# Opening phase reworked: transposition and store of each normalised block scheduled as its own step one block later, input loads on the scalar engine's queue, projections interleaved with the maxima

A Trainium2 kernel in raw Bass, reviewed for correctness before it was run.

## The reference

~~~python
import numpy as np
import jax
import jax.numpy as jnp
def _softmax(x, axis=-1):
    return jax.nn.softmax(x, axis=axis)
def _gelu(x):
    return jax.nn.gelu(x, approximate=True)
def _silu(x):
    return jax.nn.silu(x)
def _sigmoid(x):
    return jax.nn.sigmoid(x)
def _layernorm(x, axis=-1, eps=1e-05):
    m = jnp.mean(x, axis=axis, keepdims=True)
    v = jnp.var(x, axis=axis, keepdims=True)
    return (x - m) / jnp.sqrt(v + eps)
def _scatter_add(tgt, idx, src, axis=0):
    return tgt.at[idx].add(src)
def _segment_sum(src, seg, n):
    return jax.ops.segment_sum(src, seg, n)
kernel_name = 'mk_seq_preln_d1_jaxref_r4_1837bf'
def setup_inputs(seed: int=0):
    np.random.seed(seed)
    _w = jnp.asarray
    def _L0_attn_setup():
        import jax, jax.numpy as jnp
        import numpy as np
        MAX_WAVELENGTH = 10000.0
        NEG_INF = -1000000000.0
        def apply_rope(x):
            S, D = (x.shape[1], x.shape[-1])
            inv_freq = 1.0 / MAX_WAVELENGTH ** (jnp.arange(0, D, 2, dtype=jnp.float32) / D)
            t = jnp.arange(S, dtype=jnp.float32)[:, None] * inv_freq[None, :]
            emb = jnp.concatenate([t, t], axis=-1)
            cos = jnp.cos(emb)[None, :, None, :].astype(x.dtype)
            sin = jnp.sin(emb)[None, :, None, :].astype(x.dtype)
            x1, x2 = jnp.split(x, 2, axis=-1)
            rotated = jnp.concatenate([-x2, x1], axis=-1)
            return x * cos + rotated * sin
        key = jax.random.key(seed)
        k1, k2, k3 = jax.random.split(key, 3)
        B, S, dim = (2, 512, 256)
        x = jax.random.normal(k1, (B, S, dim), dtype=jnp.float32)
        w_qkv = jax.random.normal(k2, (dim, 3 * dim), dtype=jnp.float32) * dim ** (-0.5)
        w_proj = jax.random.normal(k3, (dim, dim), dtype=jnp.float32) * dim ** (-0.5)
        b_proj = jnp.zeros((dim,), dtype=jnp.float32)
        return {'x': x, 'w_qkv': w_qkv, 'w_proj': w_proj, 'b_proj': b_proj}
    _L0_attn_in = _L0_attn_setup()
    def _L0_ffn_setup():
        import jax, jax.numpy as jnp
        import numpy as np
        INPUT_SIZE = 256
        OUTPUT_SIZE = 256
        key = jax.random.key(seed)
        kx, kt, kp, ktn, kpn = jax.random.split(key, 5)
        x = jax.random.normal(kx, (8, 512, INPUT_SIZE), dtype=jnp.float32)
        theta = jax.random.normal(kt, (INPUT_SIZE, OUTPUT_SIZE), dtype=jnp.float32) * 0.02
        phi = jax.random.normal(kp, (INPUT_SIZE, OUTPUT_SIZE), dtype=jnp.float32) * 0.02
        theta_noise = jax.random.normal(ktn, (INPUT_SIZE, OUTPUT_SIZE), dtype=jnp.float32) * 0.01
        phi_noise = jax.random.normal(kpn, (INPUT_SIZE, OUTPUT_SIZE), dtype=jnp.float32) * 0.01
        return {'x': x, 'theta': theta, 'phi': phi, 'theta_noise': theta_noise, 'phi_noise': phi_noise}
    _L0_ffn_in = _L0_ffn_setup()
    _d = {'L0_attn_x': _L0_attn_in['x'], 'L0_attn_w_qkv': _L0_attn_in['w_qkv'], 'L0_attn_w_proj': _L0_attn_in['w_proj'], 'L0_attn_b_proj': _L0_attn_in['b_proj'], 'L0_ffn_theta': _L0_ffn_in['theta'], 'L0_ffn_phi': _L0_ffn_in['phi'], 'L0_ffn_theta_noise': _L0_ffn_in['theta_noise'], 'L0_ffn_phi_noise': _L0_ffn_in['phi_noise']}
    _x0 = _d['L0_attn_x']
    _d['L0_attn_x'] = jax.random.normal(jax.random.fold_in(jax.random.key(seed), 1), (4, 2048, 256), dtype=_x0.dtype)
    del _x0
    return _d
def reference(L0_attn_x, L0_attn_w_qkv, L0_attn_w_proj, L0_attn_b_proj, L0_ffn_theta, L0_ffn_phi, L0_ffn_theta_noise, L0_ffn_phi_noise):
    def _L0_attn_ref(x, w_qkv, w_proj, b_proj):
        import jax, jax.numpy as jnp
        import numpy as np
        MAX_WAVELENGTH = 10000.0
        NEG_INF = -1000000000.0
        def apply_rope(x):
            S, D = (x.shape[1], x.shape[-1])
            inv_freq = 1.0 / MAX_WAVELENGTH ** (jnp.arange(0, D, 2, dtype=jnp.float32) / D)
            t = jnp.arange(S, dtype=jnp.float32)[:, None] * inv_freq[None, :]
            emb = jnp.concatenate([t, t], axis=-1)
            cos = jnp.cos(emb)[None, :, None, :].astype(x.dtype)
            sin = jnp.sin(emb)[None, :, None, :].astype(x.dtype)
            x1, x2 = jnp.split(x, 2, axis=-1)
            rotated = jnp.concatenate([-x2, x1], axis=-1)
            return x * cos + rotated * sin
        B, S, dim = x.shape
        heads = 16
        head_dim = dim // heads
        scale = head_dim ** (-0.5)
        qkv = x @ w_qkv
        qkv = qkv.reshape(B, S, 3, heads, head_dim)
        Q, K, V = (qkv[:, :, 0], qkv[:, :, 1], qkv[:, :, 2])
        Q = apply_rope(Q)
        K = apply_rope(K)
        attn = jnp.einsum('bqhd,bkhd->bhqk', Q, K) * scale
        causal = jnp.tril(jnp.ones((S, S), dtype=bool))[None, None]
        attn = jnp.where(causal, attn, jnp.asarray(NEG_INF, attn.dtype))
        attn = jax.nn.softmax(attn, axis=-1)
        out = jnp.einsum('bhqk,bkhd->bqhd', attn, V).reshape(B, S, dim)
        return out @ w_proj + b_proj
    def _L0_ffn_ref(x, theta, phi, theta_noise, phi_noise):
        import jax, jax.numpy as jnp
        import numpy as np
        INPUT_SIZE = 256
        OUTPUT_SIZE = 256
        real = jnp.einsum('bti,io->bto', x, jnp.cos(theta + theta_noise))
        imag = jnp.einsum('bti,io->bto', x, jnp.sin(phi + phi_noise))
        return jnp.sqrt(real * real + imag * imag)
    x = L0_attn_x
    x = x + _L0_attn_ref(_layernorm(x, axis=-1), L0_attn_w_qkv, L0_attn_w_proj, L0_attn_b_proj)
    x = x + _L0_ffn_ref(_layernorm(x, axis=-1), L0_ffn_theta, L0_ffn_phi, L0_ffn_theta_noise, L0_ffn_phi_noise)
    return x
_drawn_inputs = setup_inputs
def setup_inputs(seed=0):
    import zlib
    import numpy as np
    out = dict(_drawn_inputs(seed))
    spreads = {'L0_attn_b_proj': (0.0, 0.1)}
    factors = {'L0_ffn_theta': 8.0, 'L0_ffn_theta_noise': 8.0}
    for name, (base, spread) in spreads.items():
        noise = np.random.default_rng([zlib.crc32(name.encode()), seed]).standard_normal(out[name].shape)
        drawn = base * np.exp(spread * noise) if base else spread * noise
        out[name] = jnp.asarray(drawn.astype(out[name].dtype))
    for name, factor in factors.items():
        out[name] = (out[name] * factor).astype(out[name].dtype)
    return out
~~~

## The kernel before

This version passed the check below.

Parts that the change does not touch are left out, as marked.

~~~python
from contextlib import ExitStack
import numpy as np
import concourse.bass as bass
from concourse import mybir
from concourse.alu_op_type import AluOpType as ALU
ACT = mybir.ActivationFunctionType
AX = mybir.AxisListType
F32 = mybir.dt.float32
BF16 = mybir.dt.bfloat16
P = 128
BATCH, SEQ, DIM, HEADS = 4, 2048, 256, 16
HD = DIM // HEADS
HG = 4
GROUPS = HEADS // HG
UNITS = BATCH * GROUPS
KT = DIM // P
SPAN = 512
SPANS = SEQ // SPAN
SUB = SPAN // P
TILES = SEQ // P
BLOCKS = BATCH * SPANS
GF = HG * HD
VW = 32
EPS = 1e-5
PARTS = 6
SPLIT_ROWS = PARTS * HD
Q_SLOTS = [(0, 3, 1), (3, 6, 2), (4, 5, 1)]
K_SLOTS = [(2, 5, 1), (1, 6, 4), (0, 1, 1)]
MAX_ROWS = P - SPLIT_ROWS
NEG = -1e30
ROPE_OPS = 12
REDUCE_OPS = 10
def share(item):
    return 1.0 if item[4] < item[2] // SUB else (item[2] % SUB + 1) / SUB
def vector_us(item):
    return 0.07 + 0.53 * share(item) if item[0] == "max" else 0.0
def project(d, c):
    return [("qkv", d, c, 0), ("qkv", d, c, 1)] + [("rope", d, c, n) for n in range(ROPE_OPS)]
def maxima(t):
    return [("max", 1, SUB * t + j, h, c) for j in range(SUB) for h in range(HG) for c in range(t + 1)]
AHEAD = [((1, 2), 0.01, 0.17), ((1, 3), 0.20, 0.25), ((2, 0), 0.48, 0.24), ((2, 1), 0.74, 0.24)]
def preparation():
    timed, now = [], 0.0
    def lay(items):
        nonlocal now
        for i in items:
# ... lines 47 to 50 left out
    for t in range(SPANS):
        chunks = maxima(t)
        trans = [("trans", 1, SUB * (t + 1) + j) for j in range(SUB)] if t + 1 < SPANS else []
        rows = [("maxrows", 1, t - 1, 0), ("maxrows", 1, t - 1, 1)] if t else []
        for n, i in enumerate(chunks):
            lay([i])
            if n in (4, 7) and rows:
                lay([rows.pop(0)])
            if trans and (n + 1 - len(chunks) // 4) * 5 > (SUB + 1 - len(trans)) * (len(chunks) * 3 // 4):
                lay([trans.pop(0)])
        lay(trans)
    for (d, c), start, length in AHEAD:
        items = project(d, c)
        for n, i in enumerate(items):
            at = start + (length * (n + 1) / len(items) if i[0] == "rope" else 0.02 * n)
            timed.append((now * at, i))
    timed += [(0.0, LATE[0]), (0.01 * now, LATE[1])]
    return sorted(((at / now * FULL, i) for at, i in timed), key=lambda p: p[0])
FULL = 1.005
LATE = [("maxrows", 0, SPANS - 1, 0), ("maxrows", 0, SPANS - 1, 1)]
ITEMS = preparation()
STEPS = [(t, j) for t in range(SPANS) for j in range(SUB * (t + 1))]
NSTEP = len(STEPS)
DIAG = SUB * SPANS
PLACES = 5
def widths(step):
    t, j = STEPS[step]
    return max(0, P * (j - SUB * t))
def spread():
    out, n = [], 0
    for s in range(NSTEP):
        for place in range(PLACES):
            reached = s + (1.0 if place == PLACES - 1 else 0.15 * (place + 1))
            here = []
            while n < len(ITEMS) and ITEMS[n][0] <= reached / NSTEP:
                here.append(ITEMS[n][1])
                n += 1
            out.append(here)
    out[-1] += [i for _, i in ITEMS[n:]]
    return out
PLAN = spread()
for _t in range(SPANS - 1):
    PLAN[PLACES * (STEPS.index((_t, SUB * (_t + 1) - 1)) + 1) + 4].append(("turn", 0, _t))
PLAN[-1].append(("turn", 0, SPANS - 1))
SEGMENT = [i for place in PLAN for i in place]
def opening():
    norm = [("stats", 0, 0)]
    for n in range(BLOCKS):
        norm += [("stats", 0, n + 1)] if n + 1 < BLOCKS else []
        norm += [("apply", 0, n)]
    norm += [("angles", 0)]
    def more(count):
        taken = norm[:count]
        del norm[:count]
        return taken
    items = more(8) + project(1, 0) + more(4) + project(1, 1) + more(8)
    items += [("trans", 1, j) for j in range(SUB)]
    rows = []
    for t, (d, c) in enumerate(((1, 2), (1, 3), (2, 0), (2, 1))):
        chunks = maxima(t)
        items += project(d, c)
        trans = [("trans", 1, SUB * (t + 1) + j) for j in range(SUB)] if t + 1 < SPANS else []
        for n, i in enumerate(chunks):
            items.append(i)
            if n in (4, 7) and rows:
                items.append(rows.pop(0))
            if n % 2:
                items += more(1)
            if trans and n >= len(chunks) - 2 * SUB and n % 2:
                items.append(trans.pop(0))
        rows = [("maxrows", 1, t, 0), ("maxrows", 1, t, 1)]
    return items + norm
FIRST_ITEMS = opening()
NO_BANK = ("rope", "stats", "apply", "angles")
DIAGONAL = [i for i in SEGMENT if i[0] == "max" and i[4] == i[2] // SUB]
X_BUFS = 3
RING = 3
def reader(item):
    if item[0] in ("max", "turn") or (item[0] == "trans" and item[2] < SUB and item[2] % 2):
        return "vector"
    return "scalar"
def readers(items):
    used = [reader(i) for i in items if i[0] not in NO_BANK]
    return {engine: used.count(engine) for engine in ("vector", "scalar")}
class Segment:
    def __init__(self, a, it, half):
        self.a, self.it, self.half = a, it, half
        self.first = isinstance(a, int) and a < 0
        if self.first:
            self.places = [FIRST_ITEMS]
            self.base = {"vector": 0, "scalar": 0}
        else:
            top = UNITS - 1 - a if isinstance(a, int) else 2
            self.places = [[i for i in place if i[1] <= top] for place in PLAN]
            start, each = readers(FIRST_ITEMS), readers(SEGMENT)
            self.base = {e: start[e] + each[e] * a for e in each}
            if isinstance(a, int) and a == UNITS - 1:
                missing = readers([i for i in SEGMENT if i[1] > 1])
                self.base = {e: self.base[e] - missing[e] for e in missing}
        self.bank, self.prior, self.number = {}, {}, {}
        last, count = {}, {"vector": 0, "scalar": 0}
        for i in (i for place in self.places for i in place):
            if i[0] in NO_BANK:
                continue
            bank = RING - 1 if i == ("turn", 0, SPANS - 1) else len(self.bank) % RING
            self.bank[i], self.prior[i] = bank, last.get(bank)
            last[bank] = i
# ... lines 158 to 168 left out
def layer_kernel(nc, x, w_qkv, w_proj, b_proj, theta, phi, theta_noise, phi_noise, cosines, sines,
# ... lines 170 to 173 left out
    with ExitStack() as ctx:
        def sb(name, shape, dt=F32):
            return ctx.enter_context(nc.sbuf_tensor(name, shape, dt))
        def sem(name):
            return ctx.enter_context(nc.semaphore(name))
# ... lines 179 to 186 left out
        banks = ctx.enter_context(nc.psum_tensor("banks", [P, 8, 512], F32))
# ... lines 188 to 203 left out
        with ExitStack() as stage:
            def sb2(name, shape, dt=F32):
                return stage.enter_context(nc.sbuf_tensor(name, shape, dt))
            def sem2(name):
                return stage.enter_context(nc.semaphore(name))
# ... lines 209 to 229 left out
            turns = sb2("turns", [P, KT * 2 * DIM])
            stats = sb2("stats", [P, SUB, 6])
            mv = sb2("mv", [P, 2, SUB, 2])
            rvar = sb2("rvar", [P, 2, SUB])
            rstd = sb2("rstd", [P, 2, SUB])
            xin = [stack[1][:, 0, n, :].bitcast(F32).rearrange("p (j d) -> p j d", j=SUB) for n in range(X_BUFS)]
            xn = probs[:, 0, :, :].rearrange("p (a s) n -> p a (s n)", a=2).rearrange("p a (j d) -> p a j d", j=SUB)
            xt = probs[:, 1, :, :].rearrange("p (a k) n -> p a k n", a=2)
            scores_bank = psum[0:4]
            scores_pair = [banks[:, 0:2, :], banks[:, 2:4, :]]
            ring = psum[4:4 + RING]
            out_bank = psum[7]
            s_xg = [sem2(f"span_input_loaded{n}") for n in range(2)]
            s_wg = [sem2(f"unit_weights_loaded{n}") for n in range(2)]
            s_ones = sem2("ones_set")
            s_vcopy = sem2("v_copied")
            s_scores = sem2("scores_ready")
            s_exp = sem2("exp_done")
            s_masked = sem2("diagonal_masked")
            s_av = sem2("values_summed")
            s_ocopy = sem2("output_copied")
            s_inv = sem2("denominators_inverted")
            s_ostore = [sem2(f"output_stored{n}") for n in range(2)]
            s_filled = {e: sem2(f"bank_filled_for_{e}") for e in ("vector", "scalar")}
            s_emptied = {e: sem2(f"bank_emptied_by_{e}") for e in ("vector", "scalar")}
            s_rope = sem2("rope_chain")
            s_msplit = sem2("maximum_split")
            N_EXP = 2 * NSTEP
            N_MSPLIT = 5 * SPANS
            N_ROPE = ROPE_OPS * SPANS
            def scratch_written(engine):
                for half in range(2):
                    engine.wait_ge(s_nout[half], 16 * (BLOCKS // 2))
            def segments(engine, run, opened=lambda: None):
                run(Segment(-1, -1, 1))
                opened()
                with engine.Fori(0, UNITS // 2 - 1) as it:
                    for half in range(2):
                        run(Segment(it * 2 + half, it, half))
                for half in range(2):
                    run(Segment(UNITS - 2 + half, UNITS // 2 - 1, half))
            def filled(engine, seg, item):
                engine.wait_ge(s_filled[reader(item)], seg.before(item) + 1)
            def emptied(engine, seg, item):
                engine.wait_ge(s_emptied[reader(item)], seg.before(item) + 1)
            def to_stack(qk, bank_bf, tile):
                return (qk[0:SPLIT_ROWS, :, :, tile * P:(tile + 1) * P].rearrange("p s h n -> p (s h) n"),
                        bank_bf[0:SPLIT_ROWS, :].rearrange("p (a n) -> p a n", n=P))
            def positive(value):
                return not isinstance(value, int) or value > 0
            def rope(pool, seg, i):
                _, d, c, n = i
                done = seg.unit(d) * N_ROPE + ROPE_OPS * c + n
                if positive(done):
                    pool.wait_ge(s_rope, done)
                if n < 4:
# ... lines 286 to 288 left out
                    if n == 0:
                        emptied(pool, seg, ("qkv", d, c, 1))
                        table = cos_t[:, c, :, :].unsqueeze(2).to_broadcast([P, 2 * SUB, HG, HD])
                        ins = nc.gpsimd.tensor_tensor(turned, source, table, ALU.mult)
                    elif n < 3:
                        own, other = [slice(e * HD // 2, (e + 1) * HD // 2) for e in (n - 1, 2 - n)]
                        table = sin_t[:, c, :, own].unsqueeze(2).to_broadcast([P, 2 * SUB, HG, HD // 2])
                        ins = nc.gpsimd.tensor_tensor(cross[:, :, :, own], source[:, :, :, other], table, ALU.mult)
                    else:
                        ins = nc.gpsimd.tensor_tensor(rotated[:, :], rotated[:, :], crossed[:, :], ALU.add)
                    ins.then_inc(s_rope, 1)
                    return
                k, s = (n - 4) // 2, n % 2
                last_use = ("trans", 1, SUB * ((c + 2) % SPANS) + SUB - 1)
                if n == 4 and (c >= 2 or d == 2):
                    filled(pool, seg, last_use)
                value = rotated[:, :].rearrange("p (s a d) -> p s a d", s=2, d=HD)[:, s, :, :]
                left = rest[:, s, :, :]
                by_slot = parts[:, c % 2, s, :, :].rearrange("p a (m d) -> p a m d", d=HD)
                first, last, step = (Q_SLOTS, K_SLOTS)[s][(0, 0, 1, 1)[k]]
                if k % 2 == 0:
                    src = (value, None, left)[k].unsqueeze(2)
                    count = len(range(first, last, step))
                    zero = zeros[:, :].unsqueeze(1).unsqueeze(1).to_broadcast([P, SUB * HG, count, HD])
                    ins = nc.gpsimd.tensor_tensor(by_slot[:, :, first:last:step, :],
                                                  src.to_broadcast([P, SUB * HG, count, HD]), zero, ALU.add)
                else:
                    dst = left if k == 1 else by_slot[:, :, (Q_SLOTS, K_SLOTS)[s][2][0], :]
                    ins = nc.gpsimd.tensor_tensor(dst, (value if k == 1 else left), by_slot[:, :, first, :], ALU.subtract)
                ins.then_inc(s_rope, 1)
            with nc.Block() as block:
                @block.sync
                def _(sp):
                    def load_weights(u, parity):
                        sp.dma_start(wg[:, parity, :, :], w_qkv[u % GROUPS]).then_inc(s_wg[parity], 16)
                    def load_span(u, c):
                        sp.dma_start(xg[:, c % 2, :, :],
                                     normed[u // GROUPS, :, :, c * SPAN:(c + 1) * SPAN]).then_inc(s_xg[c % 2], 16)
                    def constant(dst, src, semaphore):
                        sp.dma_start(dst, src).then_inc(semaphore, 16)
                    def load_block(n):
                        sp.dma_start(xin[n % X_BUFS], x_v[n]).then_inc(s_xin[n % X_BUFS], 16)
                    def store_normed(n):
                        sp.dma_start(normed[n // SPANS, :, :, bass.ds((n % SPANS) * SPAN, SPAN)],
                                     xt[:, n % 2, :, :]).then_inc(s_nout[n % 2], 16)
                    def load_late():
                        for src, dst, half in ((theta, trig_a, 0), (phi, trig_a, 1), (theta_noise, trig_b, 0),
                                               (phi_noise, trig_b, 1)):
                            constant(dst[:, :, half, :], src.rearrange("(k p) n -> p k n", p=P), s_trig_in)
                        constant(wproj[:, :, :], w_proj.rearrange("(k p) n -> p k n", p=P), s_late)
                        constant(bias[:, :], b_proj.rearrange("(a n) -> a n", a=1).to_broadcast([P, DIM]), s_late)
                    def run(seg):
                        for i in (i for place in seg.places for i in place):
                            if i[0] == "apply":
                                n = i[2]
                                if n + X_BUFS < BLOCKS:
                                    sp.wait_ge(s_xn, n + 1)
                                    load_block(n + X_BUFS)
                                sp.wait_ge(s_xte, n * 2 + 2)
                                store_normed(n)
                                if n in (1, 2):
                                    sp.wait_ge(s_nout[n - 1], 16)
                                    load_span(0, n - 1)
                                if n == SPANS - 1:
                                    load_late()
                            elif i[0] == "qkv" and i[3] == 1:
                                _, d, c, _ = i
                                if seg.first and d == 1 and c + 2 < SPANS:
                                    sp.wait_ge(s_nout[c], 32)
                                later = seg.unit(d) + (c + 2) // SPANS
                                if isinstance(later, int) and later >= UNITS:
                                    continue
                                filled(sp, seg, i)
                                if c == 2:
                                    load_weights(later, seg.parity(d + 1))
                                load_span(later, (c + 2) % SPANS)
                            elif i[0] == "turn":
                                t = i[2]
                                emptied(sp, seg, i)
                                u = seg.a
                                sp.dma_start(heads_v[(u // GROUPS) * SPANS + t, :, :, bass.ds((u % GROUPS) * GF, GF)],
                                             o_norm[:, t % 2, :, :]).then_inc(s_ostore[t % 2], 16)
                    constant(ident[:, :], identity, s_ident)
                    for n in range(X_BUFS):
                        load_block(n)
                    load_weights(0, 0)
                    constant(cos_t[:, :, :], cosines, s_const)
                    constant(sin_t[:, :, :], sines, s_const)
                    constant(diag_mask[:, :], corner, s_const)
                    segments(sp, run, lambda: scratch_written(sp))
                    for n in range(2):
                        sp.wait_ge(s_ostore[n], 16 + 16 * (UNITS * SPANS // 2))
                @block.tensor
                def _(pe):
                    def turn_block(n):
                        pe.wait_ge(s_xn, n + 1)
                        if n >= 2:
                            pe.wait_ge(s_xte, n * 2 - 2)
                        for k in range(KT):
                            for j in range(SUB):
                                mm = nc.tensor.transpose(psum[2 * (n % 2) + k][:, j * P:(j + 1) * P],
                                                         xn[:, n % 2, j, k * P:(k + 1) * P], ident[:, :])
                            mm.then_inc(s_xt, 1)
                    def item(seg, i):
                        if i[0] == "apply":
                            turn_block(i[2])
                        if i[0] in NO_BANK:
                            return
                        qk = stack[seg.parity(i[1])]
                        kind = i[0]
                        bank = ring[seg.bank[i]]
                        bank_bf = bank.bitcast(BF16)
                        if seg.prior[i] is not None:
                            emptied(pe, seg, seg.prior[i])
                        elif not seg.first:
                            pe.wait_ge(s_emptied["vector"], seg.base["vector"] - (seg.bank[i] < RING - 1))
                        if kind == "qkv":
                            _, d, c, pair = i
                            if pair == 0:
                                pe.wait_ge(s_xg[c % 2], (seg.unit(d) * 2 + c // 2 + 1) * 16)
                                if c == 0:
                                    pe.wait_ge(s_wg[seg.parity(d)], (seg.pair(d) + 1) * 16)
                            for j in range(2):
                                tile = 2 * pair + j
                                for k in range(KT):
                                    mm = nc.tensor.matmul(bank[:, j * 3 * GF:(j + 1) * 3 * GF],
                                                          xg[:, c % 2, k, tile * P:(tile + 1) * P], wg[:, seg.parity(d), k, :], start=(k == 0), stop=(k == KT - 1))
                            mm.then_inc(s_filled[reader(i)], 1)
                        elif kind == "trans":
                            c, j = i[2] // SUB, i[2] % SUB
                            if j == 0:
# ... lines 420 to 424 left out
                            mm.then_inc(s_filled[reader(i)], 1)
                        elif kind == "max":
                            _, _, tile, h, c = i
                            if h == 0 and c == 0 and tile % SUB == 0:
                                for n in ((2, 3) if tile == 0 else (3,)):
                                    emptied(pe, seg, ("trans", 1, tile + n))
                            wide = SPAN if c < tile // SUB else P * (tile % SUB + 1)
                            nc.tensor.matmul(bank[:, 0:wide], qk[0:SPLIT_ROWS, 0, h, tile * P:(tile + 1) * P],
                                             qk[0:SPLIT_ROWS, 1, h, c * SPAN:c * SPAN + wide],
                                             start=True, stop=True).then_inc(s_filled["vector"], 1)
                        elif kind == "maxrows":
                            _, d, t, half = i
                            if half == 0:
# ... lines 438 to 462 left out
                    def values(seg, s):
# ... lines 464 to 466 left out
                        if j >= SUB * t:
                            pe.wait_ge(s_masked, seg.a * DIAG + SUB * t + (j - SUB * t) + 1)
                        if j == 0 and t > 0:
                            pe.wait_ge(s_ocopy, seg.a * SPANS + t)
                        for h in range(HG):
# ... lines 472 to 475 left out
                    def run(seg):
# ... lines 477 to 484 left out
                        for s in range(NSTEP):
                            for place in range(PLACES):
                                if place < HG and s + 1 < NSTEP:
                                    scores(seg, s + 1, place)
                                elif place == HG:
                                    values(seg, s)
                                for i in seg.places[PLACES * s + place]:
                                    item(seg, i)
                    def opened():
                        pe.wait_ge(s_ones, 4)
                        pe.wait_ge(s_xte, 2 * BLOCKS)
                        pe.wait_ge(s_late, 32)
                    pe.wait_ge(s_ident, 16)
                    pe.wait_ge(s_pool_setup, 3)
                    segments(pe, run, opened)
                @block.scalar
                def _(act):
                    def root(n):
                        act.wait_ge(s_rvar, n + 1)
                        nc.scalar.activation(rstd[:, n % 2, :], rvar[:, n % 2, :], ACT.Sqrt).then_inc(s_std, 1)
                    def copy_block(n):
                        for k in range(KT):
                            act.wait_ge(s_xt, n * 2 + k + 1)
                            if k == 0 and n >= 2:
                                act.wait_ge(s_nout[n % 2], n // 2 * 16)
                            nc.scalar.activation(xt[:, n % 2, k, :], psum[2 * (n % 2) + k][:, :], ACT.Copy).then_inc(s_xte, 1)
                    def item(seg, i):
                        if i[0] == "stats":
                            root(i[2])
                        elif i[0] == "apply":
                            copy_block(i[2])
                        if i[0] in NO_BANK or reader(i) != "scalar":
                            return
                        kind, d = i[0], i[1]
                        qk = stack[seg.parity(d)]
                        bank = ring[seg.bank[i]]
                        bank_bf = bank.bitcast(BF16)
                        filled(act, seg, i)
                        if kind == "qkv":
                            _, _, c, pair = i
                            used = seg.unit(d) * N_ROPE + ROPE_OPS * (c - 2) + 3
                            if pair == 0 and positive(used):
                                act.wait_ge(s_rope, used)
                                act.wait_ge(s_vcopy, seg.unit(d) * SPANS + c - 1)
                            nc.scalar.activation(raw[:, c % 2, :, 2 * pair:2 * pair + 2, :],
                                                 bank[:, 0:6 * GF].rearrange("p (j s n) -> p s j n", j=2, s=3),
                                                 ACT.Copy).then_inc(s_emptied["scalar"], 1)
                        elif kind == "trans":
                            tile = i[2]
                            c = tile // SUB
                            if tile % SUB == 0:
# ... lines 536 to 538 left out
                            nc.scalar.activation(*to_stack(qk, bank_bf, tile), ACT.Copy).then_inc(s_emptied["scalar"], 1)
                        else:
                            _, _, t, half = i
                            tile = SUB * t + 2 * half
# ... lines 543 to 545 left out
                    def exps(seg, s, pair):
                        w0 = widths(s)
                        act.wait_ge(s_scores, seg.a * N_EXP + 2 * s + pair + 1)
                        if s >= 2 and pair == 0:
                            act.wait_ge(s_av, seg.a * NSTEP + s - 1)
                        src = scores_pair[pair][:, :, w0:SPAN]
                        nc.scalar.activation(probs[:, s % 2, 2 * pair:2 * pair + 2, w0:SPAN], src, ACT.Exp).then_inc(s_exp, 1)
                    def run(seg):
# ... lines 554 to 559 left out
                        for s in range(NSTEP):
                            t, j = STEPS[s]
                            for place in range(PLACES):
                                if place in (1, 3) and s + 1 < NSTEP:
                                    exps(seg, s + 1, place // 2)
                                elif place == HG and j == SUB * (t + 1) - 1:
                                    act.wait_ge(s_av, seg.a * NSTEP + s + 1)
                                    act.wait_ge(s_filled["vector"], seg.before(("turn", 0, t - 1)) + 1 if t else seg.base["vector"])
                                    nc.scalar.activation(o_raw[:, :], out_bank[:, :], ACT.Copy).then_inc(s_ocopy, 1)
                                for i in seg.places[PLACES * s + place]:
                                    item(seg, i)
                    def opened():
                        act.wait_ge(s_setup, REDUCE_OPS)
                        for k in range(KT):
                            nc.scalar.activation(wave[:, k, :], trig_a[:, k, :, :].rearrange("p s n -> p (s n)"), ACT.Sin)
# ... lines 575 to 577 left out
                def _(dve):
# ... lines 579 to 606 left out
                    def block_stats(n):
                        half = n % 2
                        dve.wait_ge(s_xin[n % X_BUFS], 16 * (n // X_BUFS + 1))
                        for j in range(SUB):
                            nc.vector.bn_stats(stats[:, j, :], xin[n % X_BUFS][:, j, :]).then_inc(s_stat, 1)
                        dve.wait_ge(s_stat, n * 9 + 4)
                        if n >= 2:
                            dve.wait_ge(s_xn, n - 1)
                        for j in range(SUB):
                            nc.vector.bn_aggr(mv[:, half, j, :], stats[:, j, :]).then_inc(s_stat, 1)
                        dve.wait_ge(s_stat, n * 9 + 8)
                        nc.vector.tensor_scalar(rvar[:, half, :], mv[:, half, :, 1], EPS, None, ALU.add).then_inc(s_stat, 1)
                        dve.wait_ge(s_stat, n * 9 + 9)
                        nc.vector.reciprocal(rvar[:, half, :], rvar[:, half, :]).then_inc(s_rvar, 1)
                    def normalise_block(n):
# ... lines 622 to 625 left out
                        for j in range(SUB):
                            last = nc.vector.tensor_scalar(xn[:, half, j, :], xin[n % X_BUFS][:, j, :], mv[:, half, j, 0:1],
                                                           rstd[:, half, j:j + 1], ALU.subtract, ALU.mult)
                        last.then_inc(s_xn, 1)
                    def item(seg, i):
                        kind = i[0]
# ... lines 632 to 666 left out
                    def maximum(seg, t, last):
# ... lines 668 to 672 left out
                        if t > 0 or not seg.first:
                            filled(dve, seg, ("maxrows", 1, t - 1, 1) if t else LATE[1])
                        nc.vector.tensor_scalar(max_parts[:, :, :, 0], row_max[:, :, :], -1.0, None, ALU.mult).then_inc(s_msplit, 1)
                        dve.wait_ge(s_msplit, base + 2)
                        nc.vector.scalar_tensor_tensor(out=max_rest[:, :, :], in0=row_max[:, :, :], scalar=-1.0,
# ... lines 678 to 702 left out
                    def opened():
                        dve.wait_ge(s_xn, BLOCKS)
                    for n in range(2):
                        nc.vector.memset(inverse[:, n:n + 1], 0.0).then_inc(s_ostore[n], 16)
# ... lines 707 to 742 left out
        with ExitStack() as stage:
            def sb3(name, shape, dt=F32):
                return stage.enter_context(nc.sbuf_tensor(name, shape, dt))
            def sem3(name):
                return stage.enter_context(nc.semaphore(name))
# ... lines 748 to 785 left out
            with nc.Block() as block:
                @block.sync
                def _(sp):
                    def load(n, half):
                        sp.dma_start(heads3[:, half, :, :], heads_v[n]).then_inc(s_load[half], 16)
                        sp.dma_start(x3[:, half, :, :], x_v[n]).then_inc(s_load[half], 16)
                    def store(n, half):
                        sp.wait_ge(s_res, n + 2)
                        sp.dma_start(out_v[n], result[:, half, :, :]).then_inc(s_store[half], 16)
                    load(0, 0)
                    load(1, 1)
                    with sp.Fori(0, BLOCKS // 2 - 1) as it:
                        for half in range(2):
                            n = it * 2 + half
                            sp.wait_ge(s_ht, n * 2 + 2)
                            sp.wait_ge(s_mid, n * 2 + 2)
                            load(n + 2, half)
                            store(n, half)
                    store(BLOCKS - 2, 0)
                    store(BLOCKS - 1, 1)
                    for half in range(2):
                        sp.wait_ge(s_store[half], 16 + 16 * (BLOCKS // 2))
                @block.tensor
                def _(pe):
                    def front(n, half, count):
# ... lines 811 to 813 left out
                        for j in range(SUB):
# ... lines 815 to 817 left out
                            if j % 2:
                                mm.then_inc(s_ht, 1)
                    def project(n):
                        if not first(n):
                            pe.wait_ge(s_mid, n * 2)
# ... lines 823 to 864 left out
                @block.scalar
                def _(act):
                    def front(n):
                        for a in range(2):
                            act.wait_ge(s_ht, n * 2 + a + 1)
                            if a == 0 and not first(n):
                                act.wait_ge(s_proj, n * 2)
                            nc.scalar.activation(heads_t[:, 2 * a:2 * a + 2, :], heads_banks[:, 2 * a:2 * a + 2, :],
                                                 ACT.Copy).then_inc(s_htc, 1)
                    def root(n):
                        act.wait_ge(s_rv, n + 1)
                        nc.scalar.activation(rstd3[:, :], rvar3[:, :], ACT.Sqrt).then_inc(s_sd, 1)
                    def back(n):
                        for a in range(2):
                            act.wait_ge(s_nt, n * 2 + a + 1)
                            if a == 0:
                                act.wait_ge(s_wave, n * SUB + 1)
                            nc.scalar.activation(xn_t[:, 2 * a:2 * a + 2, :], xn_banks[:, 2 * a:2 * a + 2, :],
                                                 ACT.Copy).then_inc(s_ntc, 1)
                        for j in range(SUB):
                            if j == 0:
                                act.wait_ge(s_pow, n * 2 + 1)
                            act.wait_ge(s_wave, n * SUB + j + 2)
                            nc.scalar.activation(squares[:, j, :], wave_banks[j % 2], ACT.Square).then_inc(s_sq, 1)
                    def modulus(n, half, count):
                        act.wait_ge(s_pow, n * 2 + 3)
                        act.wait_ge(s_store[half], count * 16 + 16)
                        nc.scalar.activation(result[:, half, :, :], power[:, :, :], ACT.Sqrt).then_inc(s_mod, 1)
                    def step(n, half, count, has_next):
# ... lines 894 to 898 left out
                        modulus(n, half, count)
                    act.wait_ge(s_mod, 1)
                    front(0)
                    root(0)
# ... lines 903 to 908 left out
                def _(dve):
# ... lines 910 to 912 left out
                    def front(n, half):
# ... lines 914 to 928 left out
                        dve.wait_ge(s_st, n * 9 + 8)
                        nc.vector.tensor_scalar(rvar3[:, :], mv3[:, :, 1], EPS, None, ALU.add).then_inc(s_st, 1)
                        dve.wait_ge(s_st, n * 9 + 9)
                        nc.vector.reciprocal(rvar3[:, :], rvar3[:, :]).then_inc(s_rv, 1)
# ... lines 933 to 980 left out
def kernel(L0_attn_x, L0_attn_w_qkv, L0_attn_w_proj, L0_attn_b_proj, L0_ffn_theta, L0_ffn_phi,
# ... lines 982 to 993 left out
    args = [nc.dram_tensor(name, a.shape, F32, kind="ExternalInput").ap() for name, a in arrays.items()]
    normed = nc.dram_tensor("normed", [BATCH, P, KT, SEQ], F32, kind="Internal").ap()
    heads_out = nc.dram_tensor("heads_out", [BATCH * SEQ, DIM], F32, kind="Internal").ap()
    out = nc.dram_tensor("out", [BATCH, SEQ, DIM], F32, kind="ExternalOutput").ap()
# ... lines 998 to 1000 left out
~~~

## The change

The opening normalises sixteen blocks of x, transposes and stores them, and prepares units 0 and 1 alongside. The change splits "apply" in two, so that the vector engine normalises block n while the tensor engine, the scalar engine and the store handle block n-1. Reloads of `xin` move to the scalar engine's DMA queue, and all four spans of unit 0 are loaded at "store" steps, after their stores have landed. The second half of each projection in the loop over `t` and its rope steps now follow seven maxima, and normalisation items are taken after every maximum.

~~~diff
--- before.py
+++ after.py
@@ -92,37 +92,41 @@
 for _t in range(SPANS - 1):
     PLAN[PLACES * (STEPS.index((_t, SUB * (_t + 1) - 1)) + 1) + 4].append(("turn", 0, _t))
 PLAN[-1].append(("turn", 0, SPANS - 1))
 SEGMENT = [i for place in PLAN for i in place]
+OPENING_BLOCKS = 12
 def opening():
     norm = [("stats", 0, 0)]
     for n in range(BLOCKS):
         norm += [("stats", 0, n + 1)] if n + 1 < BLOCKS else []
         norm += [("apply", 0, n)]
-    norm += [("angles", 0)]
+        norm += [("store", 0, n - 1)] if n else []
+    norm += [("store", 0, BLOCKS - 1), ("angles", 0)]
     def more(count):
         taken = norm[:count]
         del norm[:count]
         return taken
-    items = more(8) + project(1, 0) + more(4) + project(1, 1) + more(8)
+    items = more(9) + project(1, 0) + more(3) + project(1, 1) + more(OPENING_BLOCKS)
     items += [("trans", 1, j) for j in range(SUB)]
     rows = []
     for t, (d, c) in enumerate(((1, 2), (1, 3), (2, 0), (2, 1))):
         chunks = maxima(t)
-        items += project(d, c)
+        ahead = project(d, c)
+        items.append(ahead.pop(0))
         trans = [("trans", 1, SUB * (t + 1) + j) for j in range(SUB)] if t + 1 < SPANS else []
         for n, i in enumerate(chunks):
             items.append(i)
+            if n == 6:
+                items += ahead
             if n in (4, 7) and rows:
                 items.append(rows.pop(0))
-            if n % 2:
-                items += more(1)
+            items += more(1)
             if trans and n >= len(chunks) - 2 * SUB and n % 2:
                 items.append(trans.pop(0))
         rows = [("maxrows", 1, t, 0), ("maxrows", 1, t, 1)]
     return items + norm
 FIRST_ITEMS = opening()
-NO_BANK = ("rope", "stats", "apply", "angles")
+NO_BANK = ("rope", "stats", "apply", "store", "angles")
 DIAGONAL = [i for i in SEGMENT if i[0] == "max" and i[4] == i[2] // SUB]
 X_BUFS = 3
 RING = 3
 def reader(item):
@@ -256,8 +260,10 @@
             s_msplit = sem2("maximum_split")
             N_EXP = 2 * NSTEP
             N_MSPLIT = 5 * SPANS
             N_ROPE = ROPE_OPS * SPANS
+            def load_block(engine, n):
+                engine.dma_start(xin[n % X_BUFS], x_v[n]).then_inc(s_xin[n % X_BUFS], 16)
             def scratch_written(engine):
                 for half in range(2):
                     engine.wait_ge(s_nout[half], 16 * (BLOCKS // 2))
             def segments(engine, run, opened=lambda: None):
@@ -325,10 +331,8 @@
                         sp.dma_start(xg[:, c % 2, :, :],
                                      normed[u // GROUPS, :, :, c * SPAN:(c + 1) * SPAN]).then_inc(s_xg[c % 2], 16)
                     def constant(dst, src, semaphore):
                         sp.dma_start(dst, src).then_inc(semaphore, 16)
-                    def load_block(n):
-                        sp.dma_start(xin[n % X_BUFS], x_v[n]).then_inc(s_xin[n % X_BUFS], 16)
                     def store_normed(n):
                         sp.dma_start(normed[n // SPANS, :, :, bass.ds((n % SPANS) * SPAN, SPAN)],
                                      xt[:, n % 2, :, :]).then_inc(s_nout[n % 2], 16)
                     def load_late():
@@ -338,24 +342,24 @@
                         constant(wproj[:, :, :], w_proj.rearrange("(k p) n -> p k n", p=P), s_late)
                         constant(bias[:, :], b_proj.rearrange("(a n) -> a n", a=1).to_broadcast([P, DIM]), s_late)
                     def run(seg):
                         for i in (i for place in seg.places for i in place):
-                            if i[0] == "apply":
+                            if i[0] == "store":
                                 n = i[2]
-                                if n + X_BUFS < BLOCKS:
-                                    sp.wait_ge(s_xn, n + 1)
-                                    load_block(n + X_BUFS)
                                 sp.wait_ge(s_xte, n * 2 + 2)
                                 store_normed(n)
-                                if n in (1, 2):
-                                    sp.wait_ge(s_nout[n - 1], 16)
-                                    load_span(0, n - 1)
+                                c = {1: 0, 2: 1, 4: 2, 5: 3}.get(n)
+                                if c is not None:
+                                    sp.wait_ge(s_nout[c % 2], 16 * (c // 2 + 1))
+                                    if c >= 2:
+                                        filled(sp, seg, ("qkv", 1, c - 2, 1))
+                                    load_span(0, c)
                                 if n == SPANS - 1:
                                     load_late()
                             elif i[0] == "qkv" and i[3] == 1:
                                 _, d, c, _ = i
                                 if seg.first and d == 1 and c + 2 < SPANS:
-                                    sp.wait_ge(s_nout[c], 32)
+                                    continue
                                 later = seg.unit(d) + (c + 2) // SPANS
                                 if isinstance(later, int) and later >= UNITS:
                                     continue
                                 filled(sp, seg, i)
@@ -369,9 +373,9 @@
                                 sp.dma_start(heads_v[(u // GROUPS) * SPANS + t, :, :, bass.ds((u % GROUPS) * GF, GF)],
                                              o_norm[:, t % 2, :, :]).then_inc(s_ostore[t % 2], 16)
                     constant(ident[:, :], identity, s_ident)
                     for n in range(X_BUFS):
-                        load_block(n)
+                        load_block(sp, n)
                     load_weights(0, 0)
                     constant(cos_t[:, :, :], cosines, s_const)
                     constant(sin_t[:, :, :], sines, s_const)
                     constant(diag_mask[:, :], corner, s_const)
@@ -389,9 +393,9 @@
                                 mm = nc.tensor.transpose(psum[2 * (n % 2) + k][:, j * P:(j + 1) * P],
                                                          xn[:, n % 2, j, k * P:(k + 1) * P], ident[:, :])
                             mm.then_inc(s_xt, 1)
                     def item(seg, i):
-                        if i[0] == "apply":
+                        if i[0] == "store":
                             turn_block(i[2])
                         if i[0] in NO_BANK:
                             return
                         qk = stack[seg.parity(i[1])]
@@ -510,9 +514,12 @@
                             nc.scalar.activation(xt[:, n % 2, k, :], psum[2 * (n % 2) + k][:, :], ACT.Copy).then_inc(s_xte, 1)
                     def item(seg, i):
                         if i[0] == "stats":
                             root(i[2])
-                        elif i[0] == "apply":
+                        elif i[0] == "apply" and i[2] + X_BUFS < BLOCKS:
+                            act.wait_ge(s_xn, i[2] + 1)
+                            load_block(act, i[2] + X_BUFS)
+                        elif i[0] == "store":
                             copy_block(i[2])
                         if i[0] in NO_BANK or reader(i) != "scalar":
                             return
                         kind, d = i[0], i[1]
~~~

## The check

The check is the build for the chip, then a run in the instruction-level simulator with its race detector on. The run must end, and the outputs must be finite and agree with the reference within bounds. The ways it can end:

A. it passes
B. a data race: two accesses to the same memory (SBUF, PSUM or DRAM) that nothing orders, a PSUM bank conflict among them
C. a semaphore race: a wait that different increments can meet, or an increment or clear that is not ordered with a wait and can change what the wait sees
D. deadlock or hang: instructions wait on each other for ever, whether the build finds the cycle, the simulator stops, or the run times out
E. NaN or inf turns up in an output or on the way
F. wrong values: finite, but they differ from the reference by more than the check allows
G. a read of memory that was never written or still holds another tile's data, or an access out of bounds
H. the build refuses the kernel: no space, an operand or instruction that the hardware rules do not allow, or a check of the builder such as low-precision accumulation
I. the chip stops the program with an error

## The review, before the run

**Item order, hence deadlock.** Every engine walks the same list, so a wait is safe if it looks only at earlier items or at another engine's part of the same item.
- `norm` is stats0, stats1, apply0, then triples (stats n+1, apply n, store n-1), then the tail: 49 items.
- `more(9)` ends with store1, `more(3)` with store2, and `more(12)` with store6. The remaining 25 go 16 into t=0 and 9 into t=1, so nothing is left over.
- `qkv(1,0)` needs `load_span(0, 0)`, issued at store1. `qkv(1,1)` needs span 1, issued at store2. `qkv(1,2)` and `qkv(1,3)` need spans 2 and 3, issued at store4 and store5. All are earlier in the list.
- The new `filled(sp, seg, ("qkv", 1, c - 2, 1))` at store4 and store5 refers to projections placed before store3.

**`xin`.** The scalar engine waits `s_xn >= n + 1` and then loads block n+3 into the same slot, so both vector readers of block n have finished. Loads 3 to 15 come from applies 0 to 12, and blocks 0 to 2 still come from sync. Block n+3 is issued at apply n, before stats n+3. Each `s_xin[k]` has only one load in flight. The Trainium skill's page "DMA: Bandwidth & Descriptors" allows plain copies from both SP and ACT.

**`xn` and PSUM banks 0 to 3.** `turn_block(n)` waits `s_xn >= n + 1` and `s_xte >= 2n - 2`. Apply n needs its half of `xn` free of transposes n-2, and store n-2 precedes apply n. The lines holding that vector wait are not shown. Even a wait on turn n-1 would not close a cycle, since the tensor engine does nothing at "apply".

**`xt` and `s_nout` (least trusted).** At store4, sync issues `store_normed(4)`, which increments `s_nout[0]`, and then waits for `s_nout[0] >= 32`, meant for stores 0 and 2.
- The skill's DMA page warns that two transfers in flight on one semaphore can satisfy such a wait early.
- Here `copy_block(4)` has already waited `s_nout[0] >= 32` before producing the `s_xte >= 10` that store4 needs. Stores 0 and 2 have therefore landed before store 4 is issued, so its increments cannot stand in for theirs.
- The same holds at store5: `copy_block(5)` waited `s_nout[1] >= 32` for stores 1 and 3.
- At store1 and store2 the semaphore waited on belongs to the other parity and has a single store outstanding.

**`xg`, `wg`, `s_xg`.** Span 2 overwrites `xg[:, 0]` after `qkv(1,0,1)` has filled its bank, and span 3 does the same for `xg[:, 1]` after `qkv(1,1,1)`. The sync branch now skips those two projections with `continue`, so each span is loaded once. The order on `s_xg[0]` remains (0,0), (0,2), (1,0), (1,2), reaching 16, 32, 48 and 64. Unit 1 reads normed blocks 0 to 3, already covered by the `s_nout` waits.

**Ring banks and split projections.**
- The multiset of banked items is unchanged: 12 qkv, 16 trans, 160 max, 6 maxrows, total 194. Later segments' bases and the ring position at the end are therefore the same, and the last three items are still maxima.
- "store" joins `NO_BANK`, so it takes no ring bank and drops out of the reader counts.
- Pair 1 arrives at n=6 of at least 16 chunks, so `ahead` is always emitted.
- Rope(1,2) waits for trans(1,3), (1,3) for trans(1,7), (2,0) for trans(1,11) and (2,1) for trans(1,15). All come earlier.
- trans(1,8) in t=1 follows rope(1,2) in t=0.
- `raw` is guarded at pair 0, and pair 1 follows on the scalar engine.

**Found safe.**
- `rvar`, `rstd` and `mv` keep their `s_xn` and `s_std` chain.
- `load_late` still follows block 3.
- `angles` still follows every apply.
- Arithmetic, dtypes, shapes and allocations do not change.

The residual doubt is elided vector or pool code that might mishandle the new kind "store". The visible dispatch on the tensor and scalar engines returns on `NO_BANK`.

A 83%, B 4%, C 4%, D 5%, E 1%, F 1%, G 1%, H 1%, I 0%.

Forecast: A

## The result

The version passed the check.

## An earlier try

An earlier version of this change deadlocked:

~~~text
DeadlockException: Deadlock detected!
simulate(): machine quiescent with 52 timeline(s) still parked — deadlock:
  core 0 I-11316: parked on SemWait { wait: SyncWait { sync_type: semaphore, id: 135, ant_name: Some("bank_emptied_by_scalar"), wait_mode: sem_ge_imm, wait_value: Some(4), wait_reg: None }, receive_overhead_ns: 35 }
  core 0 I-11318: parked on DeviceAcquire { device: Engine { engine: Pool, component: WAIT_STAGE }, role: OTHER, parts: DeviceParts { mask: 65535, mode: 0 } }
  core 0 I-11320: parked on DeviceAcquire { device: Engine { engine: Pool, component: WAIT_STAGE }, role: OTHER, parts: DeviceParts { mask: 65535, mode: 0 } }
  core 0 I-11322: parked on DeviceAcquire { device: Engine { engine: Pool, component: WAIT_STAGE }, role: OTHER, parts: DeviceParts { mask: 65535, mode: 0 } }
  core 0 I-11324: parked on DeviceAcquire { device: Engine { engine: Pool, component: WAIT_STAGE }, role: OTHER, parts: DeviceParts { mask: 65535, mode: 0 } }
  core 0 I-11326: parked on DeviceAcquire { device: Engine { engine: Pool, component: WAIT_STAGE }, role: OTHER, parts: DeviceParts { mask: 65535, mode: 0 } }
[cut]
~~~

From that version to this one:

~~~diff
--- before.py
+++ after.py
@@ -341,27 +341,30 @@
                             constant(dst[:, :, half, :], src.rearrange("(k p) n -> p k n", p=P), s_trig_in)
                         constant(wproj[:, :, :], w_proj.rearrange("(k p) n -> p k n", p=P), s_late)
                         constant(bias[:, :], b_proj.rearrange("(a n) -> a n", a=1).to_broadcast([P, DIM]), s_late)
                     def run(seg):
                         for i in (i for place in seg.places for i in place):
                             if i[0] == "store":
                                 n = i[2]
                                 sp.wait_ge(s_xte, n * 2 + 2)
                                 store_normed(n)
-                                if n in (1, 2):
-                                    sp.wait_ge(s_nout[n - 1], 16)
-                                    load_span(0, n - 1)
+                                c = {1: 0, 2: 1, 4: 2, 5: 3}.get(n)
+                                if c is not None:
+                                    sp.wait_ge(s_nout[c % 2], 16 * (c // 2 + 1))
+                                    if c >= 2:
+                                        filled(sp, seg, ("qkv", 1, c - 2, 1))
+                                    load_span(0, c)
                                 if n == SPANS - 1:
                                     load_late()
                             elif i[0] == "qkv" and i[3] == 1:
                                 _, d, c, _ = i
                                 if seg.first and d == 1 and c + 2 < SPANS:
-                                    sp.wait_ge(s_nout[c], 32)
+                                    continue
                                 later = seg.unit(d) + (c + 2) // SPANS
                                 if isinstance(later, int) and later >= UNITS:
                                     continue
                                 filled(sp, seg, i)
                                 if c == 2:
                                     load_weights(later, seg.parity(d + 1))
                                 load_span(later, (c + 2) % SPANS)
                             elif i[0] == "turn":
                                 t = i[2]
~~~

## Why

**The order of items decides it.** All engines walk one list. Counting `norm`, `more(9)` ends with store1, `more(3)` gives stats4, apply3, store2, and `more(12)` ends with store6, with store3, store4 and store5 inside it. So the list reads: store1, project(1,0), store2, project(1,1), store3, store4, store5.

**The earlier try shows the slip.** It differs from this version only in the sync engine's part. It kept `sp.wait_ge(s_nout[c], 32)` at the second half of the projections of spans 0 and 1 of unit 0.
- In code order, the waiter is qkv(1,0,1) on sync, and the holder is store2, further down the same engine's list.
- `s_nout[0]` counts even blocks, so 32 needs stores 0 and 2. Sync waited for a store that it would itself issue only later.
- Span 1 is loaded at store2, so the tensor engine could not pass `pe.wait_ge(s_xg[c % 2], ...)` for qkv(1,1,0).
- The rope of (1,1) waits for `emptied(pool, seg, ("qkv", d, c, 1))`. The scalar-read items up to there are (1,0,0), (1,0,1), (1,1,0), (1,1,1), so it waits for 4.

The tool shows `bank_emptied_by_scalar` with `wait_value: Some(4)` and Pool instructions queued behind. That is the end of the chain; its head, sync's own wait, is not in the cut text. The wait at qkv(1,1,1) had the same shape, since store3 follows it. In the kernel before, store2 was part of apply2 and preceded project(1,0), so the same line was harmless.

**The repair.** Those two projections now do `continue`. The loads of spans 2 and 3 sit at store4 and store5 (`{1: 0, 2: 1, 4: 2, 5: 3}`), behind the stores that they read.
- `sp.wait_ge(s_nout[c % 2], 16 * (c // 2 + 1))` asks for 32 at both. Store 4 cannot supply a missing part of that count: `copy_block(4)` waits for `s_nout[0]` at 32 before it makes the `s_xte` value that store4 needs. `copy_block(5)` does the same for `s_nout[1]`.
- At store1 and store2 the wait for 16 is on the other parity, with one store outstanding. Dropping it there would let `load_span` read `normed` while the store is in flight (not run).
- `filled(sp, seg, ("qkv", 1, c - 2, 1))` holds the overwrite of `xg[:, c % 2]` until the last matmul that reads it. Both projections come before store3, so this wait looks backwards.
- Had the projections only lost their wait and not gained `continue`, sync would have loaded span 2 before issuing store2 and loaded it again at store4, which shifts the `s_xg` counts (not run).

**`xin` reloads.** The scalar engine waits `act.wait_ge(s_xn, i[2] + 1)` before `load_block(act, i[2] + X_BUFS)`. The normalisation of block n has then finished reading the slot. The load comes before the stats of block n+3, and each slot's semaphore has one load in flight.

**Transposes.** `turn_block(n)` keeps `s_xn >= n + 1` and `s_xte >= n * 2 - 2`. Only its place in the list moved.

**Ring banks.** `"store"` is in `NO_BANK`. Banked items stay at 12 qkv, 16 trans, 160 max and 6 maxrows, so the bases of later segments do not move. Each rope on a reused half of `parts` waits for a trans earlier in the list.

**Not settled.** The vector engine's wait before it overwrites `xn`, and most of its item dispatch, are left out above. The pass says they suffice, not by which line. No run shows whether the change is faster.

## On a chip

No run on a chip is shown. The code waits for full multiples of 16 and, on the paths traced, has no second DMA in flight that could fill the count early, which is what the Trainium skill's page "DMA: Bandwidth & Descriptors" asks for. Whether the opening gains time from loads on the scalar engine's queue is open, since that page says all issuing engines share the same 16 DMA engines.

## The review in hindsight

The forecast was right. The step that decided it is the rule in the first section, "a wait is safe if it looks only at earlier items or at another engine's part of the same item", applied with counted positions: store1 before project(1,0), store2 before project(1,1), store4 and store5 after both. As worded the rule covers deadlock alone and is a little too wide, since two engines that each wait for the other's part of one item would still stop. Applied to the earlier try, the same rule finds the fault at once, because its wait for 32 at qkv(1,0,1) looks forward to store2 on the same engine.

The review recorded the `continue` only as the reason each span is loaded once. It also removes a wait that the new list would have made impossible to meet, and the review did not say so.

The `s_nout` argument, that `copy_block(4)` and `copy_block(5)` have already waited for 32, closed the shared-semaphore doubt by a printed line. The remaining doubt, left-out code mishandling the new kind "store", was fairly marked as open, and the pass answers it.

## What to carry to other kernels

When a step is split and half of it moves later in a schedule shared by several engines, list every wait that counts on the moved half and check that none now stands before it on the engine that issues it. An engine that waits for its own later DMA stops, and the report may show only a distant engine at the end of the chain. Working out which item a printed wait value stands for, by counting that reader's items in list order, is the first step back towards the head.
